# Deformable-convolution bottleneck followed by a batch-normalised bottleneck with scaled residual

A Trainium2 kernel in Tile, and a series of changes to it. Each change is traced through the code, then its result is given.

The first block walks the (image, block, tap) steps in one loop: `sample`, `turn` and `tap` form the deformable convolution, while a budget interleaves the generators `stage_a` (first 1x1 convolution and offsets) and `stage_c` (expansion, residual, and the next block's first convolution). Near the end of that loop the generator `filters` prepares row-transformed weights for a Winograd-style 3x3 convolution, which then runs over eight half images into `y2`. Statistics of `y1` and `y2` are aggregated with `bn_aggr`, the middle half images of `y2` entering through sums that `gather` reduces from `moved`; those of the last convolution come from a Gram matrix accumulated in PSUM over transposed pixels. TensorE does the products, ScalarE most activations, VectorE the transforms and statistics, and DMAs move several intermediates through DRAM tiles. Slots of tagged pools and the dependencies recorded on each tile order all of it; the kernel writes no semaphores in the printed parts.

## The inputs

The reference program's inputs, by name, type and shape:

~~~text
x: float32 [4, 1024, 56, 56]
L0_conv_w1: float32 [256, 1024, 1, 1]
L0_conv_b1: float32 [256]
L0_conv_w_off: float32 [18, 256, 3, 3]
L0_conv_b_off: float32 [18]
L0_conv_w2: float32 [256, 256, 3, 3]
L0_conv_b2: float32 [256]
L0_conv_w3: float32 [1024, 256, 1, 1]
L0_conv_b3: float32 [1024]
L1_conv_w1: float32 [256, 1024, 1, 1]
L1_conv_b1: float32 [256]
L1_conv_g1: float32 [256]
L1_conv_be1: float32 [256]
L1_conv_w2: float32 [256, 256, 3, 3]
L1_conv_b2: float32 [256]
L1_conv_g2: float32 [256]
L1_conv_be2: float32 [256]
L1_conv_w3: float32 [1024, 256, 1, 1]
L1_conv_b3: float32 [1024]
L1_conv_g3: float32 [1024]
L1_conv_be3: float32 [1024]
L1_conv_residual_scale: float32 [1]
~~~

## The kernel

This version passes the check below. Parts that the changes do not touch are left out, as marked.

~~~python
from contextlib import ExitStack
import concourse.bass as bass
import concourse.tile as tile
from concourse import mybir
from concourse.masks import make_identity
from concourse._compat import with_exitstack
F32 = mybir.dt.float32
I32 = mybir.dt.int32
AF = mybir.ActivationFunctionType
ALU = mybir.AluOpType
N, CIN, H, W = 4, 1024, 56, 56
CB = 256
KC = CIN // 128
KB = CB // 128
HW = H * W
ROWS = 8
BLK = ROWS * W
NJ = H // ROWS
NB = N * NJ
PW = W + 2
TAPS = 9
OFFS = 2 * TAPS
QUADS = H // 4 // 2
HALF = 4 * QUADS
PIECE = QUADS * W
SEQ = (1, 2, 3, 4, 0, 5)
TARGET = (0, 0, 1, 2, 3, 3)
WIN = (2, 4, 5)
EARLY = (2, 4)
SIZES = (512, 512, 512, 512, 384, 384, 320)
STARTS = [sum(SIZES[:j]) for j in range(NJ)]
NTILES = (HW + 127) // 128
NT = 4
R2S = 5
X1S = 6
QB = ROWS * PW
QFULL = QB // 128
QREST = QB - QFULL * 128
TPAD = 1
TROWS = PW * (PW - 1) + TPAD
FIN = 12
EPS = 1e-5
COLS = {}
# ... lines 44 to 50 left out
NCOLS = _at
# ... lines 52 to 67 left out
):
    nc = tc.nc
    const = ctx.enter_context(tc.tile_pool(name="const", bufs=1))
    dram = ctx.enter_context(tc.tile_pool(name="dram", bufs=1, space=bass.MemoryType.DRAM))
    x_v = x.rearrange("n (k p) h w -> n p k (h w)", p=128)
    out_v = out.rearrange("n (k p) h w -> n p k (h w)", p=128)
    x1_d = dram.tile([N, CIN, HW], F32, tag="x1_d", name="x1_d")
    x1_v = x1_d.rearrange("n (k p) q -> n p k q", p=128)
    u0_d = dram.tile([128, KB * 3 * CB], F32, tag="u0_d", name="u0_d")
    y1_d = dram.tile([N, CB, HW], F32, tag="y1_d", name="y1_d")
    y1_v = y1_d.rearrange("n (k p) q -> n p k q", p=128)
    tables = [
        dram.tile([TROWS, 2, CB], F32, tag=f"table{n}", name=f"table{n}") for n in range(N)
    ]
    ident = const.tile([128, 128], F32, tag="ident", name="ident")
    make_identity(nc, ident)
    ch = const.tile([128, NCOLS], F32, tag="ch", name="ch")
    nc.scalar.dma_start(ch, chan)
    def col(name, k):
        c = COLS[name] + k
        return ch[:, c : c + 1]
    def cols(name, k):
        c = COLS[name]
        return ch[:, c : c + k]
    eps_t = const.tile([128, 1], F32, tag="eps", name="eps_t")
    nc.vector.memset(eps_t, EPS)
    y1_stats = const.tile([128, KB, (NB - 1) * 6], F32, tag="y1_stats", name="y1_stats")
    y1_ends = const.tile([128, KB, 3 + 6], F32, tag="y1_ends", name="y1_ends")
    y2_stats = const.tile([128, KB, 3 + (2 * 4 + 1) * 6], F32, tag="y2_stats", name="y2_stats")
    def scale_shift(stats, k, g, be, name):
        mv = const.tile([128, k, 2], F32, tag=f"mv_{name}", name=f"mv_{name}")
        for i in range(k):
            nc.vector.bn_aggr(mv[:, i, :], stats[:, i])
        return scale_shift_of(mv[:, :, 0], mv[:, :, 1], k, g, be, name)
    def scale_shift_of(mean, var, k, g, be, name, bias=None):
        sc = const.tile([128, k], F32, tag=f"sc_{name}", name=f"sc_{name}")
        sh = const.tile([128, k], F32, tag=f"sh_{name}", name=f"sh_{name}")
        nc.scalar.activation(sc, var, AF.Sqrt, bias=eps_t)
        nc.vector.reciprocal(sc, sc)
        nc.vector.tensor_mul(sc, sc, g)
        if bias is None:
            nc.vector.tensor_mul(sh, mean, sc)
            nc.vector.tensor_sub(sh, be, sh)
# ... lines 111 to 116 left out
    s_t = const.tile([128, 1], F32, tag="s_t", name="s_t")
    nc.scalar.dma_start(s_t, res_scale.to_broadcast([128, 1]))
    e_t = const.tile([128, 1], F32, tag="e_t", name="e_t")
    u_t = const.tile([128, 1], F32, tag="u_t", name="u_t")
    d_t = const.tile([128, 1], F32, tag="d_t", name="d_t")
    m_t = const.tile([128, 1], F32, tag="m_t", name="m_t")
    sp = const.tile([128, 1], F32, tag="sp", name="sp")
# ... lines 124 to 141 left out
    with ExitStack() as l0:
        wp = l0.enter_context(tc.tile_pool(name="w_l0", bufs=1))
        l0a = ExitStack()
        wa = l0a.enter_context(tc.tile_pool(name="w_l0a", bufs=1, side="right"))
        xin = l0a.enter_context(tc.tile_pool(name="xin", bufs=4, side="right"))
        worka = l0a.enter_context(tc.tile_pool(name="work_a", bufs=1, side="right"))
        xres = l0.enter_context(tc.tile_pool(name="xres", bufs=5))
        gat = l0.enter_context(tc.tile_pool(name="gat", bufs=8))
        work = l0.enter_context(tc.tile_pool(name="work", bufs=2))
        w3p = l0.enter_context(tc.tile_pool(name="work3", bufs=3))
        positions = l0.enter_context(tc.tile_pool(name="positions", bufs=1))
        pst = l0.enter_context(tc.tile_pool(name="pst", bufs=1, space=bass.MemoryType.PSUM))
        ps1 = l0.enter_context(tc.tile_pool(name="ps1", bufs=2, space=bass.MemoryType.PSUM))
        psz = l0.enter_context(tc.tile_pool(name="psz", bufs=2, space=bass.MemoryType.PSUM))
        y1_t = [wp.tile([128, 512], F32, tag=f"y1_{h}", name=f"y1_{h}") for h in range(KB)]
        w1 = wa.tile([128, KC, CB], F32, tag="w1", name="w1")
        w1_v = a_w1.rearrange("(k p) o -> p k o", p=128)
        woff = wa.tile([128, KB, 3, 64], F32, tag="woff", name="woff")
        boff = wp.tile([128, 2 * TAPS], F32, tag="boff", name="boff")
        w2 = wp.tile([128, 7, TAPS, 128], F32, tag="w2", name="w2")
        w3 = wp.tile([128, KB, CIN], F32, tag="w3", name="w3")
        c1w = wp.tile([128, KC, CB], F32, tag="c1w", name="c1w")
# ... lines 164 to 174 left out
        pos = wp.tile([128, NTILES, TAPS, 2], F32, tag="pos", name="pos")
        pix_i = wp.tile([128, NTILES], I32, tag="pix_i", name="pix_i")
        nc.gpsimd.iota(pix_i, pattern=[[128, NTILES]], base=0, channel_multiplier=1)
        pix = wp.tile([128, NTILES], F32, tag="pix", name="pix")
        nc.vector.tensor_copy(pix, pix_i)
        row = wp.tile([128, NTILES, 2], F32, tag="row", name="row")
        late = wp.tile([128, NTILES], F32, tag="late", name="late")
# ... lines 182 to 194 left out
        def load_zeros():
            zero = w3p.tile([128, CB], F32, tag="s", name="zero", bufs=8)
# ... lines 197 to 203 left out
        feat = wa.tile([128, KB, ROWS, PW], F32, tag="feat", name="feat")
        nc.vector.memset(feat, 0.0)
        offc = wa.tile([KB * 3 * OFFS, NTILES * 128], F32, tag="offc", name="offc")
# ... lines 207 to 209 left out
        def load_x(n, j, kk):
            if n == N:
                return
            if (n, j) == (0, 0):
                nc.sync.dma_start(w1[:, kk : kk + 2], w1_v[:, kk : kk + 2])
            if n == 0:
                xt = gat.tile([128, 4 * CB], F32, tag="g", name=f"xt_{n}_{j}_{kk}")
                xt = xt[:, : 2 * BLK].rearrange("p (k q) -> p k q", k=2)
            elif (n, j) == (1, 1):
                xt = work.tile([128, KB, 512], F32, tag="r2", name=f"xt_{n}_{j}_{kk}", bufs=R2S)
                xt = xt[:, :, :BLK]
            else:
                xt = xin.tile([128, 2, BLK], F32, tag="xt", name=f"xt_{n}_{j}_{kk}")
            nc.sync.dma_start(xt, x_v[n, :, kk : kk + 2, j * BLK : (j + 1) * BLK])
            xts[n, j, kk] = xt
        zero_col = wp.tile([128, 1], F32, tag="zero_col", name="zero_col")
        nc.vector.memset(zero_col, 0.0)
        def begin_with(z, bias):
            nc.scalar.activation(
                z, zero_col.to_broadcast([128, z.shape[1]]), AF.Identity, bias=bias
            )
        BEGUN, LAST = "begun", "last"
# ... lines 232 to 241 left out
        for i in range(2):
            z = psz.tile([128, 512], F32, tag="z", name=f"z_{i}")
# ... lines 244 to 248 left out
        def stage_a(n, j):
            b = n * NJ + j
            f = feat
            def clip(h, acc, bias):
                nc.scalar.activation(
                    f[:, h, :, 1 : 1 + W],
                    acc.rearrange("p (r w) -> p r w", w=W),
                    AF.Relu,
                    bias=bias,
                )
            def product(h, k, acc, start):
                nc.tensor.matmul(
                    acc,
                    w1[:, k, h * 128 : (h + 1) * 128],
                    xts[n, j, k - k % 2][:, k % 2, :],
                    start=start,
                    stop=(k == KC - 1),
                    skip_group_check=True,
                )
            following = (n, j + 1) if j + 1 < NJ else (n + 1, 0)
            if n == 0:
                sums = [
                    pst.tile([128, 512], F32, tag=f"tap{2 * (j % 2) + h}", name=f"acc1_{b}_{h}")[
# ... lines 272 to 275 left out
                for k in range(KC):
                    for h in range(KB):
                        product(h, k, sums[h], k == 0)
                    if k % 2:
                        load_x(*((0, j + 2) if j + 2 < NJ else (1, j + 2 - NJ)), k - 1)
# ... lines 281 to 283 left out
            else:
                def channels(h):
                    z = psz.tile([128, 512], F32, tag="z", name=f"acc1_{b}_{h}")[:, :BLK]
                    begin_with(z, col("a_b1", h))
                    yield
                    for k in range(KC):
                        product(h, k, z, False)
                        if k % 2:
                            if h == KB - 1 and following != (1, 1):
                                load_x(*following, k - 1)
                            yield 2 * BLK
                    clip(h, z, 0.0)
# ... lines 296 to 299 left out
            ft = worka.tile([128, QFULL + 1, CB], F32, tag="ft", name=f"ft_{b}")
            for half in range(2):
                tp = ps1.tile([128, 2, CB], F32, tag="bank", name=f"ftp_{b}_{half}")
                for i in range(2):
                    t = 2 * half + i
                    m = 128 if t < QFULL else QREST
                    for h in range(KB):
                        fv = f[:, h].rearrange("p r w -> p (r w)")
                        nc.tensor.transpose(
                            tp[:m, i, h * 128 : (h + 1) * 128],
                            fv[:, t * 128 : t * 128 + m],
                            ident,
                        )
                yield CB
                if half == 0:
                    nc.scalar.copy(ft[:, 0:2, :], tp)
                else:
                    nc.scalar.copy(ft[:, 2, :], tp[:, 0, :])
                    nc.scalar.copy(ft[:QREST, 3, :], tp[:QREST, 1, :])
            q = PW * (ROWS * j + 1)
            for corner, s in enumerate((0, PW)):
                r = q - s + TPAD
                nc.sync.dma_start(
                    tables[n][r : r + QFULL * 128, corner, :].rearrange("(t p) c -> p t c", p=128),
                    ft[:, :QFULL, :],
                )
                nc.sync.dma_start(
                    tables[n][r + QFULL * 128 : r + QB, corner, :], ft[:QREST, QFULL, :]
                )
            yield None
            pm = ps1.tile([128, BLK], F32, tag="bank", name=f"pm_{b}")
            for kj in range(3):
                for h in range(KB):
                    nc.tensor.matmul(
                        pm[64 * h : 64 * h + 64, :],
                        woff[:, h, kj, :],
# ... lines 336 to 340 left out
            part = worka.tile([128, BLK], F32, tag="part", name=f"part_{b}")
            nc.scalar.copy(part, pm)
            for ki in range(3):
                y0, y1 = ROWS * j + 1 - ki, ROWS * (j + 1) + 1 - ki
                lo, hi = max(y0, 0), min(y1, H)
                for h in range(KB):
                    to = (3 * h + ki) * OFFS
                    at = 64 * h + ki * OFFS
                    nc.sync.dma_start(
                        offc[to : to + OFFS, lo * W : hi * W],
                        part[at : at + OFFS, (lo - y0) * W : (hi - y0) * W],
                    )
        def stage_b(n, j):
            t0 = STARTS[j] // 128
            nt = (SIZES[j] + 127) // 128
            wts[n, j] = positions.tile([128, 4, nt, TAPS], F32, tag=f"wts{j}", name=f"wts_{n}_{j}")
            idxs[n, j] = positions.tile([128, nt, TAPS], I32, tag=f"idxs{j}", name=f"idxs_{n}_{j}")
            ts = slice(t0, t0 + nt)
            rows = KB * 3 * OFFS
            po = ps1.tile([128, NT, rows], F32, tag="bank", name=f"po_{n}_{j}")[:, :nt]
# ... lines 361 to 368 left out
            o = work.tile(shape, F32, tag="o", name=f"o_{n}_{j}", bufs=1)[:, :nt]
            oi = work.tile(shape, I32, tag="oi", name=f"oi_{n}_{j}", bufs=1)[:, :nt]
            fl = work.tile(shape, F32, tag="fl", name=f"fl_{n}_{j}", bufs=1)[:, :nt]
            hi = work.tile(shape, F32, tag="hi", name=f"hi_{n}_{j}", bufs=1)[:, :nt]
            lo = work.tile(shape, F32, tag="lo", name=f"lo_{n}_{j}", bufs=1)[:, :nt]
            off = worka.tile([128, BLK], F32, tag="part", name=f"off_{n}_{j}")
# ... lines 375 to 401 left out
        def sample(n, j, k):
            size = SIZES[j]
            for t in range((size + 127) // 128):
                m = min(128, size - t * 128)
                g = gat.tile([128, 4 * CB], F32, tag="g", name=f"g_{n}_{j}_{k}_{t}")
# ... lines 407 to 414 left out
                s = w3p.tile([128, CB], F32, tag="s", name=f"s_{n}_{j}_{k}_{t}", bufs=8)
# ... lines 416 to 427 left out
        def turn(n, j, k):
            size = SIZES[j]
            half = size // 2
            sts = w3p.tile([128, 7, 256], F32, tag="sts", name=f"sts_{n}_{j}_{k}", bufs=2)
            banks = [
                ps1.tile([128, 512], F32, tag="bank", name=f"stp_{n}_{j}_{k}_{h}")
# ... lines 434 to 451 left out
        PRODUCTS = ((0, 0), (1, 3), (6, 4), (3, 2), (4, 1), (5, 5), (2, 6))
        def tap(n, j, k):
            size = SIZES[j]
            half = size // 2
            if k == 0:
                accs[n, j] = [
                    pst.tile([128, 512], F32, tag=f"tap{i}", name=f"acc2_{n}_{j}_{i}")
# ... lines 459 to 471 left out
            if k == TAPS - 1:
                r2 = work.tile([128, KB, 512], F32, tag="r2", name=f"r2_{n}_{j}", bufs=R2S)
                p3, p5, p4 = (
                    w3p.tile([128, CB], F32, tag="p", name=f"p{i}_{n}_{j}", bufs=3)[:, :half]
# ... lines 476 to 496 left out
        def stage_c(n, j):
# ... lines 498 to 502 left out
            def load(k):
                if k < KC:
                    xrs[k] = xres.tile([128, 512], F32, tag="xr", name=f"xr_{b}_{k}")[:, :size]
                    nc.sync.dma_start(xrs[k], x_v[n, :, k, blk])
            def wide(k):
                z = psz.tile([128, 512], F32, tag="z", name=f"pr_{b}_{k}")[:, :size]
                nc.scalar.copy(z, xrs[k])
                load(k + 5)
                yield
                for h in range(KB):
                    nc.tensor.matmul(
                        z,
                        w3[:, h, k * 128 : (k + 1) * 128],
                        r2[:, h, :size],
                        start=False,
                        stop=(h == KB - 1),
                        skip_group_check=True,
                    )
                yield KB * size
                x1t = w3p.tile([128, 512], F32, tag="x1t", name=f"x1t_{b}_{k}", bufs=X1S)
                x1ts[k] = x1t = x1t[:, :size]
                nc.scalar.activation(x1t, z, AF.Relu, bias=col("a_b3", k))
                nc.sync.dma_start(x1_v[n, :, k, blk], x1t)
            def first(h, part):
                z = psz.tile([128, 512], F32, tag="z", name=f"acc3_{b}_{h}_{part}")[:, :size]
# ... lines 528 to 561 left out
        def statistics():
            mv = const.tile([128, KB, 2], F32, tag="mv_y1", name="mv_y1")
            count = float(N * HW - SIZES[-1])
            for h in range(KB):
                nc.vector.bn_aggr(mv[:, h, :], y1_stats[:, h])
            nc.vector.memset(y1_ends[:, :, 0], count)
            nc.vector.tensor_copy(y1_ends[:, :, 1], mv[:, :, 0])
            nc.vector.tensor_scalar_mul(y1_ends[:, :, 2], mv[:, :, 1], count)
        def last_positions(n):
            for j in (NJ - 2, NJ - 1):
                yield from stage_b(n, j)
        def filters():
            pool = l1.enter_context(tc.tile_pool(name="filters", bufs=1, side="right"))
            many = KB * (HALF + 2) * W
            ends = pool.tile([128, many], F32, tag="rows", name="ends")
            each = KB * 3 * CB
            w_0, w_2 = ends[:, :each], ends[:, each : 2 * each]
            for p in range(1, 5):
                u[p] = pool.tile([128, KB, 3, CB], F32, tag=f"u{p}", name=f"u{p}")
            u1, u2, u3, u4 = (u[p].rearrange("p h j o -> p (h j o)") for p in range(1, 5))
            rows = b_w2.rearrange("(h p) (i j) o -> i p h j o", p=128, j=3)
            for i, t in ((0, w_0), (2, w_2), (1, u3)):
                nc.sync.dma_start(t.rearrange("p (h j o) -> p h j o", h=KB, j=3), rows[i])
            yield
            stt = nc.vector.scalar_tensor_tensor
            nc.vector.tensor_add(u1, w_0, w_2)
            yield
            nc.vector.tensor_sub(u2, u3, u1)
# ... lines 590 to 594 left out
            yield
            stt(u4, w_2, 4.0, w_0, ALU.mult, ALU.add)
            yield
            stt(u3, u3, 2.0, u4, ALU.mult, ALU.add)
# ... lines 599 to 603 left out
            yield
            nc.vector.tensor_scalar_mul(w_0, w_0, 0.25)
            nc.sync.dma_start(u0_d, w_0)
            yield
            flat = pool.tile([128, many], F32, tag="rows", name="rows")
# ... lines 609 to 611 left out
            for p in EARLY:
                us[p] = pool.tile([128, KB, CB], F32, tag=f"us{p}", name=f"us{p}")
                yield from column_filters(p)
            for p in (1, 3):
                us[p] = pool.tile([128, KB, CB], F32, tag=f"us{p}", name=f"us{p}")
                nc.vector.tensor_add(us[p], u[p][:, :, 0], u[p][:, :, 1])
                yield
        def column_filters(p):
            w_0, w_1, w_2 = (u[p][:, :, j] for j in range(3))
            nc.vector.tensor_add(us[p], w_0, w_2)
            yield
            nc.vector.tensor_add(w_1, w_1, us[p])
            nc.vector.tensor_scalar_mul(w_1, w_1, 0.5)
            yield
            nc.vector.tensor_sub(us[p], us[p], w_1)
            yield
        def raw_rows(to, n, half):
            lo = HALF * half
            for h in range(KB):
                nc.sync.dma_start(
                    to[:, h].rearrange("p r w -> p (r w)"),
                    y1_v[n, :, h, lo * W : (lo + HALF + 1 - half) * W],
                )
        for kk in range(0, KC, 2):
            load_x(0, 0, kk)
        woff_in = worka.tile([128, QFULL + 1, CB], F32, tag="ft", name="woff_in")
        woff_in = woff_in.rearrange("p t c -> p (t c)")[:, : KB * 3 * 96].rearrange(
# ... lines 639 to 670 left out
        def due(n, j, k):
            if n + 1 == N or (j, k) != (NJ - 1, TAPS - 3):
                return False
            return (first_ones and first_ones[0][0] == n + 1) or {stage, upcoming} & set(running)
        def next_stage(n, j, passed):
            if first_ones and first_ones[0][0] == n + 1 and first_ones[0][1] <= j + 1:
                if first_ones[0][1] <= passed * (NJ + 1) or not last_ones:
                    running.append(stage_a(*first_ones.pop(0)))
                    return running[-1]
            if last_ones:
                return stage_c(*last_ones.pop(0))
            return None
# ... lines 683 to 689 left out
        for i, (n, j, k) in enumerate(taps):
# ... lines 691 to 701 left out
            if (n, j, k) == (N - 1, 1, 0):
                l0a.close()
                extra = filters()
            if extra and k in (1, 3, 5, 7):
                next(extra, None)
            budget += share * SIZES[j]
            passed = (STARTS[j] + SIZES[j] * k / TAPS) / HW
            while budget > 0 or due(n, j, k):
                if stage is None:
                    stage = waiting or upcoming
                    if stage is None:
                        stage = next_stage(n, j, passed)
                        if stage is None:
                            break
                    elif stage is upcoming:
                        upcoming = None
                cost = next(stage, 0)
                if cost == LAST:
                    upcoming = next_stage(n, j, passed)
                    if upcoming is not None:
                        next(upcoming)
                elif cost == 0:
                    if stage is waiting:
                        waiting = None
                    stage = None
                elif cost in (None, BEGUN):
                    if not due(n, j, k):
                        break
                else:
                    budget -= cost
        last_ones.append(done)
        while last_ones or stage or upcoming:
            if stage is None:
                if upcoming is None and len(last_ones) == 1:
                    statistics()
                stage, upcoming = upcoming or stage_c(*last_ones.pop(0)), None
            for at in stage:
                if at == LAST and last_ones:
                    upcoming = stage_c(*last_ones.pop(0))
                    next(upcoming)
            stage = None
            if upcoming and not last_ones:
                statistics()
    sc1, sh1 = scale_shift(y1_ends, KB, cols("g1", KB), cols("be1", KB), "bn1")
    y2p = ctx.enter_context(tc.tile_pool(name="y2", bufs=1))
    y2 = [y2p.tile([128, KB, HW], F32, tag=f"y2_{n}", name=f"y2_{n}") for n in range(N)]
    with l1:
        psq = l1.enter_context(tc.tile_pool(name="psq", bufs=4, space=bass.MemoryType.PSUM))
        psb = l1.enter_context(tc.tile_pool(name="psb", bufs=4, space=bass.MemoryType.PSUM))
        wino = l1.enter_context(tc.tile_pool(name="wino", bufs=1))
        stt = nc.vector.scalar_tensor_tensor
        v, vs = [], []
        for p in range(6):
            t = wino.tile([128, QUADS, KB, PW], F32, tag=f"v{p}", name=f"v{p}")
            for side in (0, PW - 1):
                nc.gpsimd.memset(t[:, :, :, side : side + 1], 0.0)
            v.append(t)
            width = W if p in WIN else PW // 2
            vs.append(wino.tile([128, QUADS, KB, width], F32, tag=f"vs{p}", name=f"vs{p}"))
        u[0] = wino.tile([128, KB, 3, CB], F32, tag="u0", name="u0")
        nc.sync.dma_start(u[0], u0_d.rearrange("p (h j o) -> p h j o", h=KB, j=3))
        u[5] = wino.tile([128, KB, 3, CB], F32, tag="u5", name="u5")
        nc.sync.dma_start(u[5], b_w2.rearrange("(h p) (i j) o -> i p h j o", p=128, j=3)[2])
        for p in range(6):
            if p not in us:
                us[p] = wino.tile([128, KB, CB], F32, tag=f"us{p}", name=f"us{p}")
        sum_t = wino.tile([128, KB, QUADS, W], F32, tag="sum_t", name="sum_t")
        far_t = wino.tile([128, KB, QUADS, W], F32, tag="far_t", name="far_t")
        parts = [(n, half) for n in range(N) for half in range(2)]
        def by_rows(flat):
            return flat.rearrange("p (r h w) -> p r h w", h=KB, w=W)
# ... lines 773 to 776 left out
        edge = wino.tile([128, KB, W], F32, tag="edge", name="edge")
        def load(i):
# ... lines 779 to 784 left out
            else:
# ... lines 786 to 789 left out
                if half:
                    nc.sync.dma_start(edge, y1_v[n, :, :, (lo - 1) * W : lo * W])
                raw_rows(land, n, half)
                for h in range(KB):
                    if half:
                        pieces.append((d[:, 0, h, :], edge[:, h], h))
                    pieces.append((d[:, 1 : 1 + HALF + 1 - half, h, :], land[:, h], h))
            nc.gpsimd.memset(d[:, HALF + 1 if half else 0], 0.0)
            for to, of, h in pieces:
                for e in range(2):
# ... lines 800 to 808 left out
        def inputs(i, d, ps):
            half_c = PW // 2
            for p in ps:
                if p in WIN and i:
                    nc.gpsimd.memset(v[p][:, :, :, 0:1], 0.0)
            for hs in [slice(h, h + 1) for h in range(KB)] if i == 0 else [slice(0, KB)]:
                def row(r):
                    return d[:, r : r + 4 * (QUADS - 1) + 1 : 4, hs, :]
                def of(p):
                    return v[p][:, :, hs, 1 : 1 + W]
                if len(ps) == 2:
                    p, q = ps
                    x = of(q)
                    y = vs[q][:, :, hs]
                    if p == 1:
                        stt(x, row(2), -4.0, row(4), ALU.mult, ALU.add)
                        stt(y, row(1), -4.0, row(3), ALU.mult, ALU.add)
                    else:
                        nc.vector.tensor_sub(x, row(4), row(2))
                        nc.vector.tensor_sub(y, row(3), row(1))
                    stt(of(p), y, float(p + 1) / 2, x, ALU.mult, ALU.add)
                    stt(of(q), y, -float(p + 1) / 2, x, ALU.mult, ALU.add)
                else:
                    (p,) = ps
                    r = 0 if p == 0 else 1
                    stt(of(p), row(r + 2), -5.0, row(r + 4), ALU.mult, ALU.add)
                    stt(of(p), row(r), 4.0, of(p), ALU.mult, ALU.add)
                for p in ps:
                    if p in WIN:
                        x0, x1 = v[p][:, :, hs, 1:half_c], v[p][:, :, hs, half_c : 2 * half_c - 1]
                        nc.vector.tensor_add(vs[p][:, :, hs, : W // 2], x1, x0)
                        nc.vector.tensor_sub(vs[p][:, :, hs, W // 2 :], x0, x1)
                        x = v[p][:, :, hs].rearrange("p r h (e c) -> p r h e c", e=2)
                        to, nxt = x[..., : half_c - 1], x[..., 1:]
                        nc.vector.tensor_sub(to, nxt, to)
                        continue
                    stt(
                        vs[p][:, :, hs], v[p][:, :, hs, : PW // 2], -1.0, v[p][:, :, hs, PW // 2 :],
                        ALU.mult, ALU.subtract,
                    )
        half_w = W // 2
        def rows_of(n, half, r):
            t = y2[n].rearrange("p o (r w) -> p o r w", w=W)
            r0 = HALF * half + r
            return t[:, :, r0 : r0 + 4 * (QUADS - 1) + 1 : 4, :]
        def halves(i, p):
            n, half = parts[i]
            to = rows_of(n, half, TARGET[p])
            return to[:, :, :, 0:W:2], to[:, :, :, 1:W:2]
        def bank(pool, tag, i, p, width):
            t = pool.tile([128, 512], F32, tag=tag, name=f"{tag}{p}_{i}")
            return t[:, : KB * QUADS * width].rearrange("p (o r c) -> p o r c", o=KB, c=width)
        def products(ps, terms, first=False, last=False, alone=False):
            for o in range(KB):
                of = slice(o * 128, (o + 1) * 128)
# ... lines 864 to 896 left out
        def middle(i, p, q):
            if p in WIN:
                even, _ = halves(i, p)
                products(q, [(u[p][:, :, 1], vs[p][..., :half_w])])
                nc.scalar.copy(even, q)
        def end(i, p, q):
# ... lines 903 to 915 left out
            else:
                products(
                    q,
                    [(us[p], vs[p][..., :half_w]), (u[p][:, :, 2], vs[p][..., 1 : 1 + half_w])],
                    last=True,
                )
                nc.vector.tensor_sub(even, even, q)
            r = [rows_of(n, half, k) for k in range(4)]
            def stats(k, of=None, more=0):
                if i in ENDS:
                    of = r[k] if of is None else of
                    for o in range(KB):
                        at = 3 + (ENDS.index(i) * 4 + k + more) * 6
                        nc.vector.bn_stats(y2_stats[:, o, at : at + 6], of[:, o])
            if p == 2:
                nc.vector.tensor_add(sum_t, r[0], r[1])
                nc.vector.tensor_sub(r[1], r[0], r[1])
            elif p == 4:
                nc.vector.tensor_add(far_t, r[2], r[3])
                nc.vector.tensor_sub(r[3], r[2], r[3])
# ... lines 936 to 941 left out
                if i == 0:
                    stats(1)
                    stats(2)
            elif p == 0:
                nc.vector.tensor_add(r[0], r[0], sum_t)
                stats(0)
                if i:
                    stats(1)
                    stats(2)
            elif closing:
                stats(3, even)
                stats(3, odd, 1)
            elif p == 5:
                nc.vector.tensor_add(r[3], r[3], far_t)
                stats(3)
        ENDS = (0, len(parts) - 1)
        between = len(parts) - 2
        CUTS = 2
        moved = wino.tile([128, 2, KB, between * CUTS], F32, tag="moved", name="moved")
        mv_0 = wino.tile([128, KB, 2], F32, tag="mv_0", name="mv_0")
        away = wino.tile([128, KB], F32, tag="away", name="away")
        passed = wino.tile([128, HALF * W // CUTS], F32, tag="passed", name="passed")
        in_sum = wino.tile([128, 2, KB], F32, tag="in_sum", name="in_sum")
        def reference():
            for o in range(KB):
                nc.vector.bn_aggr(mv_0[:, o, :], y2_stats[:, o, 3 : 3 + 4 * 6])
            nc.vector.tensor_scalar_mul(away, mv_0[:, :, 0], -1.0)
# ... lines 969 to 984 left out
        def gather():
            count = float(between * HALF * W)
            whole = y2_stats[:, :, 0:3]
            nc.vector.tensor_reduce(in_sum, moved, mybir.AxisListType.X, ALU.add)
# ... lines 989 to 995 left out
        for ps in ((1, 2), (3, 4), (0,), (5,)):
            inputs(0, ds[0], ps)
            for p in ps:
                if p == 0:
                    nc.vector.tensor_add(us[p], u[p][:, :, 0], u[p][:, :, 1])
                elif p in WIN and p not in EARLY:
                    for _ in column_filters(p):
                        pass
        before, passing = None, iter(())
        for i, p in [(i, p) for i in range(len(parts)) for p in SEQ] + [(len(parts), None)]:
            begun = begin(i, p) if p is not None else None
            if before is not None:
                j, q, _ = before
                end(*before)
                if j + 1 < len(parts) and q in (2, 4, 0, 5):
                    inputs(j + 1, ds[j + 1], (q - 1, q) if q in (2, 4) else (q,))
                if q == SEQ[-1]:
                    if j == 0:
                        reference()
                    elif j not in ENDS:
                        passing = passes(j)
                for _ in range(2):
                    next(passing, None)
                if (j, q) == (len(parts) - 1, SEQ[-2]):
                    gather()
            if p is not None:
                middle(i, p, begun)
            if p == SEQ[0] and i + 1 < len(parts):
                ds[i + 1] = load(i + 1)
            before = (i, p, begun)
    sc2, sh2 = scale_shift(y2_stats, KB, cols("g2", KB), cols("be2", KB), "bn2")
    l3 = ExitStack()
    ps2 = l3.enter_context(tc.tile_pool(name="ps2_l1", bufs=1, space=bass.MemoryType.PSUM))
    ps1 = l3.enter_context(tc.tile_pool(name="ps1_l1", bufs=6, space=bass.MemoryType.PSUM))
    fin = ctx.enter_context(tc.tile_pool(name="fin", bufs=FIN))
    c3w = fin.tile([128, KB, CIN], F32, tag="c3w", name="c3w", bufs=1)
    nc.sync.dma_start(c3w, b_w3.rearrange("(h p) o -> p h o", p=128))
    quarter = c3w.rearrange("p h (r e m) -> p e h r m", e=2, m=128)
    c3s = fin.tile([128, 4, KC // 2, 128], F32, tag="c3s", name="c3s", bufs=1)
    def sums_of_filters():
        nc.vector.tensor_add(c3s[:, 0], quarter[:, 1, 0], quarter[:, 1, 1])
        nc.vector.tensor_sub(c3s[:, 1], c3s[:, 0], quarter[:, 0, 0])
        nc.vector.tensor_sub(c3s[:, 2], quarter[:, 0, 0], quarter[:, 1, 0])
        nc.vector.tensor_sub(c3s[:, 3], quarter[:, 0, 1], c3s[:, 1])
    def wide(n, j, k, name):
        pz = ps1.tile([128, BLK], F32, tag="bank", name=f"{name}_{n}_{j}_{k}")
        for h in range(KB):
            nc.tensor.matmul(
                pz,
                c3w[:, h, k * 128 : (k + 1) * 128],
                y2[n][:, h, j * BLK : (j + 1) * BLK],
                start=(h == 0),
                stop=(h == KB - 1),
            )
        return pz
    stat = ctx.enter_context(tc.tile_pool(name="stat", bufs=1))
    gram = stat.tile([128, KB, KB, 128], F32, tag="gram", name="gram")
    both = stat.tile([128, KB, 2], F32, tag="both", name="both")
    ref, dev = both[:, :, 0], both[:, :, 1]
    ref_all = stat.tile([128, CB], F32, tag="ref_all", name="ref_all")
    ones = stat.tile([128, 1], F32, tag="ones", name="ones")
    nc.vector.memset(ones, 1.0)
    prod = stat.tile([128, KB, CIN], F32, tag="prod", name="prod")
    mom = stat.tile([128, 3, KC], F32, tag="mom", name="mom")
    chunks = [(n, at, min(128, HW - at)) for n in range(N) for at in range(0, HW, 128)]
    with ExitStack() as l2:
        pixp = l2.enter_context(tc.tile_pool(name="pixels", bufs=3))
        acc_g = ps2.tile([128, KB, 512], F32, tag="acc", name="acc_g")
        def pixels(i, between=None):
            tp = ps1.tile([128, 2, CB], F32, tag="bank", name=f"tp_{i}")
            for c, (n, at, m) in enumerate(chunks[i : i + 2]):
                for h in range(KB):
                    nc.tensor.transpose(
                        tp[:m, c, h * 128 : (h + 1) * 128], y2[n][:, h, at : at + m], ident
                    )
                if c == 0 and between is not None:
                    between()
            yt = pixp.tile([128, 2, CB + 1], F32, tag="ytp", name=f"ytp_{i}")
            return tp, yt
        def centred(i, tp, yt):
            nc.gpsimd.memset(yt[:, :, CB : CB + 1], 1.0)
            ms = [m for _, _, m in chunks[i : i + 2]]
            for c in range(2) if min(ms) < 128 else (slice(0, 2),):
                m = ms[c] if isinstance(c, int) else 128
                of = ref_all if isinstance(c, int) else (
                    ref_all.rearrange("p (o c) -> p o c", o=1).to_broadcast([128, 2, CB])
                )
                nc.vector.tensor_tensor(yt[:m, c, :CB], tp[:m, c, :], of[:m], ALU.subtract)
        def moments(i, yt):
            for c, (n, at, m) in enumerate(chunks[i : i + 2]):
                for h in range(KB):
                    nc.tensor.matmul(
                        acc_g[:, h, : CB + 1 - h * 128],
                        yt[:m, c, h * 128 : (h + 1) * 128],
                        yt[:m, c, h * 128 :],
                        start=(i == 0 and c == 0),
                        stop=(i + c == len(chunks) - 1),
                    )
        def relu(n, at, to):
            for h in range(KB):
                ys = y2[n][:, h, at:to]
                nc.scalar.activation(
                    ys, ys, AF.Relu, bias=sh2[:, h : h + 1], scale=sc2[:, h : h + 1]
                )
        relu(0, 0, 128)
        nc.vector.tensor_reduce(ref, y2[0][:, :, :128], mybir.AxisListType.X, ALU.add)
        nc.vector.tensor_scalar_mul(ref, ref, 1.0 / 128)
        first = ps1.tile([128, 512], F32, tag="bank", name="first")
        def mean_row():
            for h in range(KB):
                nc.tensor.matmul(
                    first[:, h * 128 : (h + 1) * 128],
                    ref[:, h : h + 1].to_broadcast([128, 128]),
                    ident,
                    start=True,
                    stop=True,
                )
# ... lines 1113 to 1115 left out
        for i in range(0, len(chunks), 2):
            n, at, m = chunks[i + 1]
            while done * BLK < n * HW + at + m:
                relu(done // NJ, done % NJ * BLK, (done % NJ + 1) * BLK)
                done += 1
            tp, yt = pixels(i, mean_row if i == 0 else None)
            if i == 0:
                nc.vector.tensor_copy(ref_all, first[:, :CB])
            centred(i, tp, yt)
            if before is not None:
                moments(*before)
            before = (i, yt)
        moments(*before)
        total = float(N * HW)
# ... lines 1130 to 1132 left out
        nc.vector.tensor_scalar_mul(dev[:, 1:2], acc_g[:, 1, 128:129], 1.0 / total)
        nc.vector.tensor_add(ref, ref, dev)
        raw = {}
        def ahead(count):
            for _ in range(count):
                j, k = divmod(len(raw), KC)
                t = stat.tile([128, BLK], F32, tag=f"raw{j}_{k}", name=f"raw_{j}_{k}")
                nc.scalar.copy(t, wide(0, j, k, "pa"))
                raw[0, j, k] = t
        ahead(1)
        sums_of_filters()
        mirror = ps1.tile([128, 512], F32, tag="bank", name="mirror")
        nc.tensor.transpose(mirror[:, :128], gram[:, 0, 1], ident)
        nc.vector.tensor_copy(gram[:, 1, 0], mirror[:, :128])
        ahead(1)
        pm3 = ps1.tile([128, KC, 3], F32, tag="bank", name="pm3")
        def sums(k, at, of, by):
            for h in range(KB):
                nc.tensor.matmul(
                    pm3[:, k, at],
                    of[:, h, k * 128 : (k + 1) * 128],
# ... lines 1154 to 1157 left out
        for half in range(2):
            for h in range(KB):
                pg = ps1.tile([128, 512], F32, tag="bank", name=f"pg_{h}_{half}")
# ... lines 1161 to 1182 left out
    def neighbours(two):
        (n, j), (m, i) = two
        return n == m and i == j + 1
    def move(issue, k, two, t, store):
        for (n, j), of in [(two[0], t)] if neighbours(two) else zip(
            two, (t[:, :BLK], t[:, BLK:])
        ):
            blk = slice(j * BLK, j * BLK + of.shape[1])
            if store:
                issue(out_v[n, :, k, blk], of)
            else:
                issue(of, x1_v[n, :, k, blk])
    def load_x1(two, k):
        t = fin.tile([128, 2 * BLK], F32, tag="x1f", name=f"x1f_{two[0][0]}_{two[0][1]}_{k}")
        move(nc.sync.dma_start, k, two, t, False)
        return t
    def add(t, k, e, ps):
        to = t[:, e * BLK : (e + 1) * BLK]
        nc.vector.scalar_tensor_tensor(to, ps, sc3[:, k : k + 1], to, ALU.mult, ALU.add)
    def finish(t, k, two):
        nc.scalar.activation(t, t, AF.Relu, bias=sh3[:, k : k + 1])
        move(nc.scalar.dma_start, k, two, t, True)
# ... lines 1205 to 1209 left out
    tsum = ctx.enter_context(tc.tile_pool(name="tsum", bufs=2))
    quarters = {}
    def sums_of_input(two):
# ... lines 1213 to 1215 left out
        t = tsum.tile([128, 4, BLK], F32, tag="t", name=f"t_{two[0][0]}_{two[0][1]}")
# ... lines 1217 to 1229 left out
    psf = ctx.enter_context(tc.tile_pool(name="psf", bufs=2, space=bass.MemoryType.PSUM))
    class Pair:
        def __init__(self, i, two, r):
            self.i, self.two, self.r = i, two, r
            self.b11, self.b21, self.b22, self.t = quarters[two]
            self.k = 2 * r
            self.low, self.high = (load_x1(two, self.k + d) for d in range(2))
        def bank(self, tag):
            t = psf.tile([128, 512], F32, tag=tag, name=f"{tag}_{self.i}")
            return t[:, :BLK]
        def product(self, to, wt, x, start, stop):
            nc.tensor.matmul(to, wt, x, start=start, stop=stop, skip_group_check=True)
        def a(self, e, h):
            return quarter[:, e, h, self.r]
        def s(self, which):
            return c3s[:, which, self.r]
        def p1(self):
            self.c11, self.u, self.v = (self.bank(tag) for tag in ("c11", "u", "v"))
            self.product(self.c11, self.a(0, 0), self.b11, True, False)
            if self.i < 2:
                self.product(self.u, self.a(0, 0), self.b11, True, False)
            else:
                nc.scalar.copy(self.u, self.c11)
        def p2(self):
            self.product(self.c11, self.a(0, 1), self.b21, False, True)
            add(self.low, self.k, 0, self.c11)
        def p5(self):
            self.product(self.v, self.s(0), self.t[:, 0], True, False)
            add(self.high, self.k + 1, 1, self.v)
        def p6(self):
            self.product(self.u, self.s(1), self.t[:, 1], False, False)
            add(self.low, self.k, 1, self.u)
        def p3(self):
            self.product(self.v, self.s(3), self.b22, False, True)
            add(self.low, self.k, 1, self.v)
        def p7(self):
            self.product(self.u, self.s(2), self.t[:, 2], False, False)
            add(self.high, self.k + 1, 1, self.u)
        def p4(self):
            self.product(self.u, self.a(1, 1), self.t[:, 3], False, True)
            add(self.high, self.k + 1, 0, self.u)
# ... lines 1271 to 1294 left out
def kernel(**inputs):
# ... lines 1296 to 1300 left out
    def per_channel(v):
        return v.reshape(-1, 128).T
    A, B = "L0_conv_", "L1_conv_"
# ... lines 1304 to 1327 left out
    for name, v in laid.items():
        v = _np.ascontiguousarray(v)
        arrays[f"in_{name}_dram"] = v
        args.append(
            nc.dram_tensor(
# ... lines 1333 to 1335 left out
    args.append(nc.dram_tensor("out_0_dram", (N, CIN, H, W), F32, kind="ExternalOutput").ap())
# ... lines 1337 to 1341 left out
~~~

## The check

Each version is built for the chip and then run in the instruction-level simulator with its race detector on. The run must end, and the outputs must be finite and agree with the reference within bounds. A version can fail by a data race (a PSUM bank conflict among them), a semaphore race, a deadlock, NaN or inf, wrong values, a read of memory that it has not written, or a refusal by the build. The simulator fills memory that was never written with NaN and refuses most reads of bytes that still belong to an earlier tile. Tile gives a tile its slot at its first write; tiles of one tag take their slots in the order in which the code first writes them, while other ready work may be reordered; a deadlock over slots is found when the kernel is built.

## Change 1, to the kernel above

~~~diff
--- before.py
+++ after.py
@@ -73,6 +73,7 @@
     out_v = out.rearrange("n (k p) h w -> n p k (h w)", p=128)
     x1_d = dram.tile([N, CIN, HW], F32, tag="x1_d", name="x1_d")
     x1_v = x1_d.rearrange("n (k p) q -> n p k q", p=128)
+    us0_d = dram.tile([128, KB * CB], F32, tag="us0_d", name="us0_d")
     u0_d = dram.tile([128, KB * 3 * CB], F32, tag="u0_d", name="u0_d")
     y1_d = dram.tile([N, CB, HW], F32, tag="y1_d", name="y1_d")
     y1_v = y1_d.rearrange("n (k p) q -> n p k q", p=128)
@@ -604,6 +605,12 @@
             yield
             nc.vector.tensor_scalar_mul(w_0, w_0, 0.25)
             nc.sync.dma_start(u0_d, w_0)
+            us_0 = w3p.tile([128, 512], F32, tag="x1t", name="us_0", bufs=X1S)
+            w_00 = w_0.rearrange("p (h j o) -> p h j o", h=KB, j=3)
+            nc.vector.tensor_add(
+                us_0.rearrange("p (h o) -> p h o", h=KB), w_00[:, :, 0], w_00[:, :, 1]
+            )
+            nc.sync.dma_start(us0_d, us_0)
             yield
             flat = pool.tile([128, many], F32, tag="rows", name="rows")
             first_rows.append(flat.rearrange("p (h r w) -> p h r w", h=KB, w=W))
@@ -765,6 +772,7 @@
         for p in range(6):
             if p not in us:
                 us[p] = wino.tile([128, KB, CB], F32, tag=f"us{p}", name=f"us{p}")
+        nc.sync.dma_start(us[0], us0_d.rearrange("p (h o) -> p h o", h=KB))
         sum_t = wino.tile([128, KB, QUADS, W], F32, tag="sum_t", name="sum_t")
         far_t = wino.tile([128, KB, QUADS, W], F32, tag="far_t", name="far_t")
         parts = [(n, half) for n in range(N) for half in range(2)]
@@ -996,9 +1004,7 @@
         for ps in ((1, 2), (3, 4), (0,), (5,)):
             inputs(0, ds[0], ps)
             for p in ps:
-                if p == 0:
-                    nc.vector.tensor_add(us[p], u[p][:, :, 0], u[p][:, :, 1])
-                elif p in WIN and p not in EARLY:
+                if p in WIN and p not in EARLY:
                     for _ in column_filters(p):
                         pass
         before, passing = None, iter(())
@@ -1033,10 +1039,10 @@
     quarter = c3w.rearrange("p h (r e m) -> p e h r m", e=2, m=128)
     c3s = fin.tile([128, 4, KC // 2, 128], F32, tag="c3s", name="c3s", bufs=1)
     def sums_of_filters():
-        nc.vector.tensor_add(c3s[:, 0], quarter[:, 1, 0], quarter[:, 1, 1])
-        nc.vector.tensor_sub(c3s[:, 1], c3s[:, 0], quarter[:, 0, 0])
-        nc.vector.tensor_sub(c3s[:, 2], quarter[:, 0, 0], quarter[:, 1, 0])
-        nc.vector.tensor_sub(c3s[:, 3], quarter[:, 0, 1], c3s[:, 1])
+        nc.gpsimd.tensor_add(c3s[:, 0], quarter[:, 1, 0], quarter[:, 1, 1])
+        nc.gpsimd.tensor_sub(c3s[:, 1], c3s[:, 0], quarter[:, 0, 0])
+        nc.gpsimd.tensor_sub(c3s[:, 2], quarter[:, 0, 0], quarter[:, 1, 0])
+        nc.gpsimd.tensor_sub(c3s[:, 3], quarter[:, 0, 1], c3s[:, 1])
     def wide(n, j, k, name):
         pz = ps1.tile([128, BLK], F32, tag="bank", name=f"{name}_{n}_{j}_{k}")
         for h in range(KB):
~~~

The change computes `us[0]` early in `filters` into an `x1t` tile `us_0`, passes it through `us0_d` instead of adding it later, and moves `sums_of_filters` from `nc.vector` to `nc.gpsimd`. Two things are to be checked: whether `us_0` gets and releases its `x1t` slot without a cycle against the tiles of `stage_c`, and whether `us[0]` holds the sum of the first two columns of `u[0]` before `products` reads it.

`us_0` is a [128, 512] tile of tag `x1t`, so it shares `X1S` = 6 slots with the tiles of `wide`. The diff gives it one writer, the `nc.vector.tensor_add` over `w_00`, and one reader, `nc.sync.dma_start(us0_d, us_0)`. Let s be the next `x1t` tile that `wide` writes. Slots come from a free pool, and the slot for s is freed by tiles ahead of s. `us_0` takes that slot under the same condition, returns it after one add and one DMA that need nothing from s, and s claims it then. The readers that free it use neither `us_0` nor `us0_d`, whose load comes after this loop, so no circle closes.

The add reads `w_0` after the factor 0.25, and the same `w_0` reaches `u[0]` through `u0_d`, so the sums are equal. The Trainium skill (DMA: Bandwidth & Descriptors) says that only the completion semaphore orders dependent DMAs. Both DMAs name `us0_d`, so the load of `us[0]` carries that wait, and `products` waits for the load.

`c3w` and `c3s` are SBUF tiles, which GpSimd can access; the matmuls through `s` wait for its writes.

Verdict: it passes the check.

Result: the version passed the check.

## Change 2, to the kernel above

~~~diff
--- before.py
+++ after.py
@@ -1068,8 +1068,6 @@
                     nc.tensor.transpose(
                         tp[:m, c, h * 128 : (h + 1) * 128], y2[n][:, h, at : at + m], ident
                     )
-                if c == 0 and between is not None:
-                    between()
             yt = pixp.tile([128, 2, CB + 1], F32, tag="ytp", name=f"ytp_{i}")
             return tp, yt
         def centred(i, tp, yt):
@@ -1101,15 +1099,14 @@
         nc.vector.tensor_reduce(ref, y2[0][:, :, :128], mybir.AxisListType.X, ALU.add)
         nc.vector.tensor_scalar_mul(ref, ref, 1.0 / 128)
         first = ps1.tile([128, 512], F32, tag="bank", name="first")
-        def mean_row():
-            for h in range(KB):
-                nc.tensor.matmul(
-                    first[:, h * 128 : (h + 1) * 128],
-                    ref[:, h : h + 1].to_broadcast([128, 128]),
-                    ident,
-                    start=True,
-                    stop=True,
-                )
+        for h in range(KB):
+            nc.tensor.matmul(
+                first[:, h * 128 : (h + 1) * 128],
+                ref[:, h : h + 1].to_broadcast([128, 128]),
+                ident,
+                start=True,
+                stop=True,
+            )
         relu(0, 128, BLK)
         done = 1
         before = None
@@ -1118,7 +1115,7 @@
             while done * BLK < n * HW + at + m:
                 relu(done // NJ, done % NJ * BLK, (done % NJ + 1) * BLK)
                 done += 1
-            tp, yt = pixels(i, mean_row if i == 0 else None)
+            tp, yt = pixels(i)
             if i == 0:
                 nc.vector.tensor_copy(ref_all, first[:, :CB])
             centred(i, tp, yt)
~~~

The change issues the `mean_row` matmuls inline right after `first` is allocated, ahead of the remaining `relu` and the transposes of `pixels`, rather than between the first two transposed chunks. Two things are to be checked: whether `first` and `tp_0` take their `bank` slots of `ps1` in an order that can always proceed, and whether `first` is built from the finished `ref` and stays intact until copied into `ref_all`.

`ps1` of this phase has 6 slots of one bank, and `acc_g` takes the other 2 of 8 banks. `first` is now the first tile written under `bank` and `tp_0` the second, so both find a free slot. `first` waits for `ref` and `ident`; `tp_0` waits for the `relu` results and `ident`. The copy into `ref_all` stands after the transposes in the code but needs the two matmuls and none of the transposes, and `centred` then releases `tp_0`. Every wait points back to earlier work.

`tensor_reduce` and `tensor_scalar_mul` write `ref` ahead of the matmuls, which read that tile and so wait for both. The matmuls for h = 0 and h = 1 fill columns 0 to 127 and 128 to 255 of one bank, each with `start=True`. The Trainium skill (PSUM — Partial Sum Buffer) says such a start clears the written bits and leaves the data, so the first half survives, and nothing accumulates onto it. The transposes write another bank. `tensor_copy(ref_all, first[:, :CB])` therefore reads both complete halves, and the later `tensor_add(ref, ref, dev)` is ordered behind the matmuls' reads.

Verdict: it passes the check.

Result: the version passed the check.

## Change 3, to the kernel above

~~~diff
--- before.py
+++ after.py
@@ -73,6 +73,7 @@
     out_v = out.rearrange("n (k p) h w -> n p k (h w)", p=128)
     x1_d = dram.tile([N, CIN, HW], F32, tag="x1_d", name="x1_d")
     x1_v = x1_d.rearrange("n (k p) q -> n p k q", p=128)
+    us0_d = dram.tile([128, KB * CB], F32, tag="us0_d", name="us0_d")
     u0_d = dram.tile([128, KB * 3 * CB], F32, tag="u0_d", name="u0_d")
     y1_d = dram.tile([N, CB, HW], F32, tag="y1_d", name="y1_d")
     y1_v = y1_d.rearrange("n (k p) q -> n p k q", p=128)
@@ -604,6 +605,12 @@
             yield
             nc.vector.tensor_scalar_mul(w_0, w_0, 0.25)
             nc.sync.dma_start(u0_d, w_0)
+            us_0 = w3p.tile([128, 512], F32, tag="x1t", name="us_0", bufs=X1S)
+            w_00 = w_0.rearrange("p (h j o) -> p h j o", h=KB, j=3)
+            nc.vector.tensor_add(
+                us_0.rearrange("p (h o) -> p h o", h=KB), w_00[:, :, 0], w_00[:, :, 1]
+            )
+            nc.sync.dma_start(us0_d, us_0)
             yield
             flat = pool.tile([128, many], F32, tag="rows", name="rows")
             first_rows.append(flat.rearrange("p (h r w) -> p h r w", h=KB, w=W))
@@ -765,6 +772,7 @@
         for p in range(6):
             if p not in us:
                 us[p] = wino.tile([128, KB, CB], F32, tag=f"us{p}", name=f"us{p}")
+        nc.sync.dma_start(us[0], us0_d.rearrange("p (h o) -> p h o", h=KB))
         sum_t = wino.tile([128, KB, QUADS, W], F32, tag="sum_t", name="sum_t")
         far_t = wino.tile([128, KB, QUADS, W], F32, tag="far_t", name="far_t")
         parts = [(n, half) for n in range(N) for half in range(2)]
@@ -945,12 +953,6 @@
             elif p == 0:
                 nc.vector.tensor_add(r[0], r[0], sum_t)
                 stats(0)
-                if i:
-                    stats(1)
-                    stats(2)
-            elif closing:
-                stats(3, even)
-                stats(3, odd, 1)
             elif p == 5:
                 nc.vector.tensor_add(r[3], r[3], far_t)
                 stats(3)
@@ -996,9 +998,9 @@
         for ps in ((1, 2), (3, 4), (0,), (5,)):
             inputs(0, ds[0], ps)
             for p in ps:
-                if p == 0:
+                if p not in WIN:
                     nc.vector.tensor_add(us[p], u[p][:, :, 0], u[p][:, :, 1])
-                elif p in WIN and p not in EARLY:
+                elif p not in EARLY:
                     for _ in column_filters(p):
                         pass
         before, passing = None, iter(())
~~~

The change routes an early sum `us_0` through `us0_d` into `us[0]`, widens the later `us[p]` additions to all `p` outside `WIN`, and removes several `stats` calls from `end`. Two things are to be checked: whether every `y2_stats` entry that `scale_shift` aggregates is written for the last part, and whether `us[0]`, `us[1]` and `us[3]` hold their intended sums after being written twice.

`y2_stats` has 3 + 9 * 6 = 57 columns per channel group. `stats` writes six columns at `3 + (ENDS.index(i) * 4 + k + more) * 6`, and `ENDS` is (0, 7). Part 0 fills columns 3 to 26, and `gather` owns `y2_stats[:, :, 0:3]`. For part 7, `stats(0)` fills 27 to 32 and `stats(3)` fills 45 to 50. The deleted `stats(1)` and `stats(2)` under `if i:` were the writers of 33 to 44, since the other pair stands under `if i == 0:`; the deleted `stats(3, odd, 1)` wrote 51 to 56.

`scale_shift(y2_stats, ...)` calls `bn_aggr` on `stats[:, i]`, all 57 columns. Eighteen of them were never written, so this read meets uninitialised SBUF. A chip would fold stale bytes into the mean and variance.

The additions outside `WIN` cover p = 1, 3 and 0. `filters` built `us[1]` and `us[3]` from the same two columns, and `column_filters` alters only p = 2, 4 and 5. `us[0]` receives equal sums twice, ordered on one tile. Those values hold; the aggregation of `y2_stats` does not.

Verdict: it reads memory that it has not written, or goes out of bounds.

Result: the version read memory that it had not written, or went out of bounds.

~~~text
RuntimeError: Attempt to read data for sbuf tensor y2_stats_79 (id: 11) accessed memory that's partially uninitialized
~~~

## Change 4, on top of change 2

~~~diff
--- before.py
+++ after.py
@@ -73,6 +73,7 @@
     out_v = out.rearrange("n (k p) h w -> n p k (h w)", p=128)
     x1_d = dram.tile([N, CIN, HW], F32, tag="x1_d", name="x1_d")
     x1_v = x1_d.rearrange("n (k p) q -> n p k q", p=128)
+    us0_d = dram.tile([128, KB * CB], F32, tag="us0_d", name="us0_d")
     u0_d = dram.tile([128, KB * 3 * CB], F32, tag="u0_d", name="u0_d")
     y1_d = dram.tile([N, CB, HW], F32, tag="y1_d", name="y1_d")
     y1_v = y1_d.rearrange("n (k p) q -> n p k q", p=128)
@@ -604,6 +605,12 @@
             yield
             nc.vector.tensor_scalar_mul(w_0, w_0, 0.25)
             nc.sync.dma_start(u0_d, w_0)
+            us_0 = w3p.tile([128, 512], F32, tag="x1t", name="us_0", bufs=X1S)
+            w_00 = w_0.rearrange("p (h j o) -> p h j o", h=KB, j=3)
+            nc.vector.tensor_add(
+                us_0.rearrange("p (h o) -> p h o", h=KB), w_00[:, :, 0], w_00[:, :, 1]
+            )
+            nc.sync.dma_start(us0_d, us_0)
             yield
             flat = pool.tile([128, many], F32, tag="rows", name="rows")
             first_rows.append(flat.rearrange("p (h r w) -> p h r w", h=KB, w=W))
@@ -765,6 +772,7 @@
         for p in range(6):
             if p not in us:
                 us[p] = wino.tile([128, KB, CB], F32, tag=f"us{p}", name=f"us{p}")
+        nc.sync.dma_start(us[0], us0_d.rearrange("p (h o) -> p h o", h=KB))
         sum_t = wino.tile([128, KB, QUADS, W], F32, tag="sum_t", name="sum_t")
         far_t = wino.tile([128, KB, QUADS, W], F32, tag="far_t", name="far_t")
         parts = [(n, half) for n in range(N) for half in range(2)]
@@ -996,9 +1004,7 @@
         for ps in ((1, 2), (3, 4), (0,), (5,)):
             inputs(0, ds[0], ps)
             for p in ps:
-                if p == 0:
-                    nc.vector.tensor_add(us[p], u[p][:, :, 0], u[p][:, :, 1])
-                elif p in WIN and p not in EARLY:
+                if p in WIN and p not in EARLY:
                     for _ in column_filters(p):
                         pass
         before, passing = None, iter(())
@@ -1033,10 +1039,10 @@
     quarter = c3w.rearrange("p h (r e m) -> p e h r m", e=2, m=128)
     c3s = fin.tile([128, 4, KC // 2, 128], F32, tag="c3s", name="c3s", bufs=1)
     def sums_of_filters():
-        nc.vector.tensor_add(c3s[:, 0], quarter[:, 1, 0], quarter[:, 1, 1])
-        nc.vector.tensor_sub(c3s[:, 1], c3s[:, 0], quarter[:, 0, 0])
-        nc.vector.tensor_sub(c3s[:, 2], quarter[:, 0, 0], quarter[:, 1, 0])
-        nc.vector.tensor_sub(c3s[:, 3], quarter[:, 0, 1], c3s[:, 1])
+        nc.gpsimd.tensor_add(c3s[:, 0], quarter[:, 1, 0], quarter[:, 1, 1])
+        nc.gpsimd.tensor_sub(c3s[:, 1], c3s[:, 0], quarter[:, 0, 0])
+        nc.gpsimd.tensor_sub(c3s[:, 2], quarter[:, 0, 0], quarter[:, 1, 0])
+        nc.gpsimd.tensor_sub(c3s[:, 3], quarter[:, 0, 1], c3s[:, 1])
     def wide(n, j, k, name):
         pz = ps1.tile([128, BLK], F32, tag="bank", name=f"{name}_{n}_{j}_{k}")
         for h in range(KB):
@@ -1061,7 +1067,7 @@
     with ExitStack() as l2:
         pixp = l2.enter_context(tc.tile_pool(name="pixels", bufs=3))
         acc_g = ps2.tile([128, KB, 512], F32, tag="acc", name="acc_g")
-        def pixels(i, between=None):
+        def pixels(i):
             tp = ps1.tile([128, 2, CB], F32, tag="bank", name=f"tp_{i}")
             for c, (n, at, m) in enumerate(chunks[i : i + 2]):
                 for h in range(KB):
~~~

The change computes `us[0]` early through `us_0` and `us0_d`, moves `sums_of_filters` to `nc.gpsimd`, and drops the `between` parameter of `pixels`. Two things are to be checked: whether `us_0` can take an `x1t` slot and read `w_0` before `flat` reuses the `rows` slot, and whether `c3s` is built from operands GpSimd can access, each part complete before its readers.

`ends` and `flat` share tag `rows` of a pool with `bufs=1`, and `w_0` is a view of `ends`. The first write of `flat` must wait for every access of `ends`, and the `us_0` add is traced ahead of it. That add needs one of `X1S` = 6 `x1t` slots. The slot that the next tile of `wide` would take is freed by tiles ahead of that tile; `us_0` takes it first, holds it for one add and one DMA to `us0_d`, and returns it. Neither step needs `flat` or a later `x1t` tile, so `flat` follows without a circle. `us[0]` is then loaded from `us0_d`, ordered behind the store by that tile.

`c3w` and `c3s` come from `fin`, an SBUF pool, so no operand lies in PSUM, which GpSimd cannot reach. `c3s[:, 1]` reads `c3s[:, 0]`, and `c3s[:, 3]` reads `c3s[:, 1]`. Each read waits for its writer, on the same partitions. Each matmul through `s` waits for the part that it reads.

The call is `pixels(i)` in the version it starts from, so the dropped parameter is unused.

Verdict: it passes the check.

Result: the version passed the check.
